# A change to a kernel

A Trainium2 kernel in raw Bass. Each change is traced through the code before it is run; then its result is given, and at the end why.

## The inputs

From the reference program:

~~~python
kernel_name = 'mk_audio_tower_d1_tok_audfeat1024_r4_3d0579'
~~~

The reference program's inputs, by name, type and shape:

~~~text
x: float32 [32, 128, 375]
L0_tok_W: float32 [256, 128]
L0_tok_b: float32 [256]
L0_attn_wq: float32 [256, 256]
L0_attn_bq: float32 [256]
L0_attn_wk: float32 [128, 256]
L0_attn_bk: float32 [128]
L0_attn_wv: float32 [128, 256]
L0_attn_bv: float32 [128]
L0_attn_wo: float32 [256, 256]
L0_attn_bo: float32 [256]
L0_attn_ln_g: float32 [256]
L0_attn_ln_b: float32 [256]
L0_ffn_w_gate: float32 [1024, 256]
L0_ffn_w_up: float32 [1024, 256]
L0_ffn_w_down: float32 [256, 1024]
~~~

## The kernel

This version passes the check below. Parts that the changes do not touch are left out, as marked.

~~~python
import concourse.bass as bass
from concourse import mybir
from contextlib import ExitStack
FP32 = mybir.dt.float32
BF16 = mybir.dt.bfloat16
ALU = mybir.AluOpType
ACT = mybir.ActivationFunctionType
AX = mybir.AxisListType
B, C, T = 32, 128, 375
E = 256
H, HK, D = 16, 8, 16
KV = HK * D
INNER = 1024
P = 125
TILES = T // P
HALVES = E // 128
QUADS = H // 4
STEPS = QUADS * TILES
PARTS = 3
Q_BLOCKS = (0, 0, 0, 1, 1, 2)
K_BLOCKS = (0, 1, 2, 0, 1, 0)
BLOCKS = len(Q_BLOCKS)
Q_RUNS = ((0, 0, 3), (3, 1, 2), (5, 2, 1))
K_RUNS = ((0, 3), (3, 2), (5, 1))
STACK_DMAS = len(Q_RUNS) + len(K_RUNS)
ROWS = BLOCKS * D
SHIFT_ROWS = ROWS + PARTS
HH = H // 2
NJ = INNER // 128
CHUNK = 512
ALPHA = 0.1
LN_EPS = 1e-5
MIN_AMAX = 1e-5
MAX_FACTOR = 127.0 / MIN_AMAX
MAGIC = 12582912.0
VEC = {"tok_b": (0, 256), "ln_g": (256, 512), "ln_b": (512, 768), "bo": (768, 1024), "bv": (1024, 1152)}
WQ, WK, WV, WO, WG, WU, WD = range(7)
SCORES, MAXIMA, PROJECT, EMBED, OUTPUT = 0, 1, 2, 3, -1
USES = [
# ... lines 40 to 47 left out
NAME_AT = {slot: name for slot, name, _ in USES}
STAGE_OF = {name: stage for _, name, stage in USES}
def live(it, stage):
    return not isinstance(it, int) or 0 <= it + stage < B
def clear_semaphores(nc, semaphores):
    with nc.Block() as block:
        @block.sync
        def _(sp):
            for s in semaphores:
                sp.sem_clear(s)
def wait_alone(engine, semaphore, value, passed):
    engine.wait_ge(semaphore, value)
    engine.sem_inc(passed, 1)
def run_iterations(engine, iteration):
    for it in range(-EMBED, 1):
        iteration(it, it % 2)
    with engine.Fori(0, (B - EMBED - 1) // 2) as pair:
        for e in range(2):
            iteration(pair * 2 + (1 + e), (1 + e) % 2)
    for it in range(B - EMBED, B + 1):
        iteration(it, it % 2)
def prepare_weights(nc, ins, w, gu_scratch, down_scratch):
    qkv_t, wo_t, gu_t, down_t, tokw_t, vectors, qk_bias = ins
    with ExitStack() as ctx:
        sb = lambda n, s, d: ctx.enter_context(nc.sbuf_tensor(n, s, d))
        sem = lambda n: ctx.enter_context(nc.semaphore(n))
        total_ps = ctx.enter_context(nc.psum_tensor("total_ps", [128, CHUNK], FP32))
        qkv_f = sb("qkv_f", [128, HALVES, E + 2 * KV], FP32)
        wo_f = sb("wo_f", [128, HALVES, E], FP32)
        gu_f = sb("gu_f", [128, HALVES, 2 * INNER], FP32)
        down_f = sb("down_f", [128, NJ, E], FP32)
        gu_b = sb("gu_b", [128, HALVES, 2 * INNER], BF16)
        down_b = sb("down_b", [128, NJ, E], BF16)
        sums = sb("sums", [128, 7], FP32)
        inverse = sb("inverse", [128, 7], FP32)
        ones = sb("ones", [128, 128], FP32)
        loaded = [sem(f"w_loaded{i}") for i in range(4)]
        small_loaded = sem("w_small_loaded")
        ones_set = sem("w_ones_set")
        ident_zero = sem("w_ident_zero")
        constants_set = sem("w_constants_set")
        sums_ready = sem("w_sums_ready")
        ffn_saved = sem("w_ffn_saved")
        total_ready = sem("w_total_ready")
        vector_step = sem("w_vector_step")
        block = ctx.enter_context(nc.Block())
        pieces = [
            (WQ, qkv_f[:, :, 0:E], w.qkv[:, :, 0:E], E * E, 0),
            (WK, qkv_f[:, :, E:E + KV], w.qkv[:, :, E:E + KV], E * KV, 0),
            (WV, qkv_f[:, :, E + KV:E + 2 * KV], w.qkv[:, :, E + KV:E + 2 * KV], E * KV, 0),
            (WO, wo_f[:, :, :], w.wo[:, :, :], E * E, 1),
            (WG, gu_f[:, :, 0:INNER], gu_b[:, :, 0:INNER], E * INNER, 2),
            (WU, gu_f[:, :, INNER:2 * INNER], gu_b[:, :, INNER:2 * INNER], E * INNER, 2),
            (WD, down_f[:, :, :], down_b[:, :, :], E * INNER, 3),
        ]
        @block.sync
        def _(sp):
            sp.dma_start(qkv_f[:, :, :], qkv_t.rearrange("(h p) n -> p h n", p=128)).then_inc(loaded[0], 16)
            sp.dma_start(wo_f[:, :, :], wo_t.rearrange("(h p) n -> p h n", p=128)).then_inc(loaded[1], 16)
            sp.dma_start(gu_f[:, :, :], gu_t.rearrange("(h p) n -> p h n", p=128)).then_inc(loaded[2], 16)
            sp.dma_start(down_f[:, :, :], down_t.rearrange("(h p) n -> p h n", p=128)).then_inc(loaded[3], 16)
            sp.dma_start(w.tokw[:, :], tokw_t).then_inc(small_loaded, 16)
            sp.dma_start(w.vec[:, :], vectors.broadcast_to((P, vectors.shape[1]))).then_inc(small_loaded, 16)
            sp.dma_start(w.qk_bias[:, :], qk_bias).then_inc(small_loaded, 16)
            sp.wait_ge(vector_step, 5)
            sp.dma_start(gu_scratch, gu_b[:, :, :]).then_inc(ffn_saved, 16)
            sp.dma_start(down_scratch, down_b[:, :, :]).then_inc(ffn_saved, 16)
            sp.wait_ge(ffn_saved, 32)
            sp.wait_ge(small_loaded, 48)
        @block.gpsimd
        def _(pool):
            nc.gpsimd.memset(ones[:, :], 1.0).then_inc(ones_set, 1)
            nc.gpsimd.memset(w.ident[:, :], 0.0).then_inc(ident_zero, 1)
            nc.gpsimd.memset(w.ident16[:, :], 0.0).then_inc(ident_zero, 1)
            nc.gpsimd.memset(w.decay[:, :], 1.0 - ALPHA)
            nc.gpsimd.memset(w.unit_step[:, :], 1.0 / 127.0)
            nc.gpsimd.memset(w.power[:, :], -0.5).then_inc(constants_set, 1)
            pool.wait_ge(ident_zero, 2)
            for m in (w.ident, w.ident16):
                nc.gpsimd.affine_select(out=m[:, :], in_=m[:, :], compare_op=ALU.not_equal, fill=1.0, base=0,
                                        pattern=[[-1, 128]], channel_multiplier=1).then_inc(constants_set, 1)
            pool.wait_ge(constants_set, 3)
        @block.tensor
        def _(pe):
            pe.wait_ge(ones_set, 1)
            pe.wait_ge(sums_ready, 7)
            nc.tensor.matmul(total_ps[:, 0:7], ones[:, :], sums[:, :], start=True, stop=True).then_inc(total_ready, 1)
        @block.vector
        def _(dve):
            seen = set()
            for i, src, _, _, load in pieces:
                if load not in seen:
                    seen.add(load)
                    dve.wait_ge(loaded[load], 16)
                nc.vector.tensor_reduce(sums[:, i:i + 1], src, axis=AX.XY, op=ALU.add,
                                        apply_absolute_value=True).then_inc(sums_ready, 1)
            dve.wait_ge(total_ready, 1)
            for i, _, _, size, _ in pieces:
                last = nc.vector.tensor_scalar(w.scale[:, i:i + 1], total_ps[:, i:i + 1], 1.0 / size, MIN_AMAX,
                                               ALU.mult, ALU.max)
            last.then_inc(vector_step, 1)
            dve.wait_ge(vector_step, 1)
            nc.vector.tensor_scalar(w.step[:, :], w.scale[:, :], 1.0 / 127.0, None, ALU.mult)
            nc.vector.reciprocal(inverse[:, :], w.scale[:, :]).then_inc(vector_step, 1)
            dve.wait_ge(vector_step, 2)
            for i, src, _, _, _ in pieces:
                last = nc.vector.tensor_scalar(src, src, inverse[:, i:i + 1], MAGIC, ALU.mult, ALU.add)
            last.then_inc(vector_step, 1)
            dve.wait_ge(vector_step, 3)
            for i, src, _, _, _ in pieces:
                last = nc.vector.tensor_scalar(src, src, -MAGIC, -1.0, ALU.add, ALU.max)
            last.then_inc(vector_step, 1)
            dve.wait_ge(vector_step, 4)
            for i, src, dst, _, _ in pieces:
                last = nc.vector.tensor_scalar(dst, src, 1.0, None, ALU.min)
            last.then_inc(vector_step, 1)
            dve.wait_ge(vector_step, 5)
def attention_stage(nc, x, w, resid, k_scratch, q_scratch, shift_scratch):
    with ExitStack() as ctx:
        sb = lambda n, s, d: ctx.enter_context(nc.sbuf_tensor(n, s, d))
        semaphores = []
        def sem(name):
            semaphores.append(ctx.enter_context(nc.semaphore(name)))
            return semaphores[-1]
        vec = lambda n: w.vec[:, VEC[n][0]:VEC[n][1]]
        scores_ps = ctx.enter_context(nc.psum_tensor("scores_ps", [128, 2, 2, CHUNK], FP32))
        maxima_ps = ctx.enter_context(nc.psum_tensor("maxima_ps", [128, 2, CHUNK], FP32))
        heads_ps = ctx.enter_context(nc.psum_tensor("heads_ps", [128, CHUNK], FP32))
        work_ps = ctx.enter_context(nc.psum_tensor("work_ps", [128, CHUNK], FP32))
        work16_ps = work_ps[:, :].bitcast(BF16)
        q_stack = [sb(f"q_stack{p}", [SHIFT_ROWS, H, T], BF16) for p in range(2)]
        k_stack = [sb(f"k_stack{p}", [SHIFT_ROWS, HK, T], BF16) for p in range(2)]
        values = [sb(f"values{p}", [P, TILES, HK, 32], FP32) for p in range(2)]
# ... lines 181 to 215 left out
        max_taken = [sem(f"max_taken{n}") for n in range(STEPS // 2)]
        heads_done = [sem(f"heads_done{q}") for q in range(QUADS)]
        heads_copied = [sem(f"heads_copied{q}") for q in range(QUADS)]
        filled = {name: sem(f"filled_{name}") for _, name, _ in USES}
        emptied = {name: sem(f"emptied_{name}") for _, name, _ in USES}
        passed = sem("passed")
        stage_open = sem("stage_open")
        x_loaded = sem("x_loaded")
        ends_ready = sem("ends_ready")
        scanned = sem("scanned")
        average_ready = sem("average_ready")
        h_stat = sem("h_stat")
        h_centred_ready = sem("h_centred_ready")
# ... lines 229 to 247 left out
        a_affine = sem("a_affine")
        a_scaled = sem("a_scaled")
        u_squares_ready = sem("u_squares_ready")
        u_amax_ready = sem("u_amax_ready")
        a_quantised = sem("a_quantised")
        bias_added = sem("bias_added")
        clear_semaphores(nc, semaphores)
        block = ctx.enter_context(nc.Block())
        H_STEPS, A_STEPS, SPLIT_STEPS, SHIFT_STEPS = 2, 4, 4, 5
        tile_cols = lambda t: slice(P * t, P * (t + 1))
        def resid_tiles(b):
            return resid[:, bass.ds(b * TILES, TILES), :]
        def resid_tile(b, t, n=1):
            return resid[:, bass.ds(b * TILES + t, n), :]
        @block.sync
        def _(sp):
            sp.wait_ge(stage_open, 4)
            def save_shift(half, b, parity):
                wait_alone(sp, emptied[f"shift{half}"], b + 1, passed)
                if not isinstance(b, int) or b > 0:
                    wait_alone(sp, shift_loaded[half], b * 16, passed)
                sp.dma_start(shift_scratch[half], shift_t[half][:, :]).then_inc(shift_saved[half], 16)
                wait_alone(sp, shift_saved[half], b * 16 + 16, passed)
                sp.dma_start(q_stack[parity][ROWS:SHIFT_ROWS, HH * half:HH * (half + 1), :],
                             shift_scratch[half].rearrange("(p h) n -> p h n", p=PARTS)).then_inc(shift_loaded[half], 16)
            def save_parts(i, b):
                wait_alone(sp, split_step[i], b * SPLIT_STEPS + SPLIT_STEPS, passed)
                dst = k_scratch if i == 0 else q_scratch[i - 1]
                sp.dma_start(dst.rearrange("p c n -> c p n") if i else dst.rearrange("p d h n -> (d h) p n"), parts[:, i, :, :]).then_inc(parts_saved[i], 16)
            def load_stack(half, b, parity):
                wait_alone(sp, parts_saved[1 + half], b * 16 + 16, passed)
                for at, part, repeats in Q_RUNS:
                    sp.dma_start(q_stack[parity][D * at:D * (at + repeats), HH * half:HH * (half + 1), :],
                                 q_scratch[half][part].rearrange("(d h) n -> d (h n)", d=D).unsqueeze(0)
                                 .broadcast_to((repeats, D, HH * T))).then_inc(stack_loaded[half], 16)
                for at, n in K_RUNS:
                    sp.dma_start(k_stack[parity][D * at:D * (at + n), HK // 2 * half:HK // 2 * (half + 1), :],
                                 k_scratch[0:n, :, HK // 2 * half:HK // 2 * (half + 1), :].rearrange("p d h n -> p d (h n)")).then_inc(stack_loaded[half], 16)
            def iteration(it, parity):
                s, m, c, d = it + SCORES, it + MAXIMA, it + PROJECT, it + EMBED
                if live(it, EMBED):
                    if not isinstance(d, int) or d > 0:
                        wait_alone(sp, scanned, d * 2, passed)
                    sp.dma_start(x_sb[:, :], x[bass.ds(d, 1)].rearrange("a c t -> (a c) t")).then_inc(x_loaded, 16)
                if live(it, SCORES):
                    save_shift(1, s, parity)
                if live(it, MAXIMA):
                    save_parts(2, m)
                    if not isinstance(m, int) or m > 1:
                        wait_alone(sp, scores_ready[STEPS - 1], m * 2 - 2, passed)
                    load_stack(1, m, 1 - parity)
                if live(it, MAXIMA):
                    save_shift(0, m, 1 - parity)
                if live(it, PROJECT):
                    if not isinstance(c, int) or c > 0:
                        for half in range(2):
                            wait_alone(sp, stack_loaded[half], c * (STACK_DMAS * 16), passed)
                    save_parts(0, c)
                    save_parts(1, c)
                    if live(it, SCORES):
                        wait_alone(sp, scores_ready[STEPS // 2 - 1], s * 2 + 2, passed)
                    wait_alone(sp, parts_saved[0], c * 16 + 16, passed)
                    load_stack(0, c, parity)
            run_iterations(sp, iteration)
        @block.tensor
        def _(pe):
            pe.wait_ge(stage_open, 4)
            def work_bank_free(name, it):
                order = [u[1] for u in USES]
                at = order.index(name)
                for back in range(1, len(order) + 1):
                    earlier = order[(at - back) % len(order)]
                    b = it - (1 if back > at else 0)
                    if live(b, STAGE_OF[earlier]):
                        pe.wait_ge(emptied[earlier], b + STAGE_OF[earlier] + 1)
                        return
            def turn(dst, src, ident):
                return nc.tensor.transpose(dst, src, ident)
            def work(name, it):
# ... lines 327 to 373 left out
            def slot(i, it):
                if i in NAME_AT and live(it, STAGE_OF[NAME_AT[i]]):
                    work(NAME_AT[i], it)
# ... lines 377 to 390 left out
                                 k_stack[parity][0:ROWS, head // 2, :], start=True, stop=True)\
                    .then_inc(max_ready[n // 2], 1)
            def scores(n, k, s, parity):
                q, t = divmod(n, TILES)
                if n % (STEPS // 2) == 0 and k == 0:
                    pe.wait_ge(shift_loaded[n // (STEPS // 2)], s * 16 + 16)
                if n > 0:
                    pe.wait_ge(probs_ready[n - 1], s * 2 + (k + 1))
                elif not isinstance(s, int) or s > 0:
                    pe.wait_ge(probs_ready[STEPS - 1], s * 2 + (k - 1))
                for g in range(2):
                    last = nc.tensor.matmul(scores_ps[0:P, k, g, 0:T], k_stack[parity][:, 2 * q + k, tile_cols(t)],
                                            q_stack[parity][:, 4 * q + 2 * k + g, :], start=True, stop=True)
# ... lines 404 to 419 left out
            def iteration(it, parity):
                s, m = it + SCORES, it + MAXIMA
                for n in range(STEPS):
                    slot(2 * n, it)
                    if live(it, MAXIMA):
                        score_for_maximum(n, 0, m, 1 - parity)
                    if live(it, SCORES):
                        scores(n, 0, s, parity)
                    if live(it, MAXIMA):
                        score_for_maximum(n, 1, m, 1 - parity)
                    if live(it, SCORES):
                        scores(n, 1, s, parity)
                    slot(2 * n + 1, it)
                    if live(it, MAXIMA):
                        score_for_maximum(n, 2, m, 1 - parity)
                    if n > 0 and live(it, SCORES):
                        weigh_values(n - 1, s, parity)
                    if n == 0 and live(it, OUTPUT):
                        weigh_values(STEPS - 1, it + OUTPUT, 1 - parity)
                    if live(it, MAXIMA):
                        score_for_maximum(n, 3, m, 1 - parity)
            run_iterations(pe, iteration)
        @block.scalar
        def _(act):
            def exps(n, k, s):
                act.wait_ge(scores_ready[n], s * 2 + (k + 1))
                nc.scalar.activation(probs[:, n % TILES, 2 * k:2 * k + 2, :], scores_ps[0:P, k, :, 0:T], ACT.Exp,
                                     scale=float(D) ** -0.5).then_inc(probs_ready[n], 1)
            def copy_heads(q, b):
                act.wait_ge(heads_done[q], b + 1)
                if q == 0 and (not isinstance(b, int) or b > 0):
                    act.wait_ge(filled["back2"], b)
# ... lines 452 to 480 left out
            def centre(tiles, src, dst, negmean, done):
                for t in tiles:
                    nc.scalar.activation(dst(t), src(t), ACT.Identity, bias=negmean[:, t:t + 1]).then_inc(done, 1)
            def squares(tiles, src, out, junk, done):
                for t in tiles:
                    nc.scalar.activation(junk[:, t, :], src[:, t, :], ACT.Square, accum_out=out[:, t:t + 1])\
                        .then_inc(done, 1)
            def centre_heads(t, o):
                act.wait_ge(a_stat, o * TILES + t + 1)
                centre([t], lambda t: attn[:, t, :], lambda t: attn[:, t, :], a_negmean, a_centred_ready)
            def square_heads(t, o):
                act.wait_ge(a_centred_ready, o * TILES + t + 1)
                squares([t], attn, a_squares, square_junk[0], a_squares_ready)
            def centre_tokens(t, d):
                if t == 0:
                    wait_alone(act, h_stat, d + 1, passed)
                    if not isinstance(d, int) or d > 0:
                        wait_alone(act, filled["x1"], d, passed)
                centre([t], lambda t: resid_tile(d, t).rearrange("p a e -> p (a e)"),
                       lambda t: h_centred[:, t, :], h_negmean, h_centred_ready)
            def square_tokens(t, d):
                act.wait_ge(h_centred_ready, d * TILES + t + 1)
                squares([t], h_centred, h_squares, square_junk[2], h_squares_ready)
            def square_affine(t, o):
                if t == 0:
                    act.wait_ge(a_affine, o + 1)
                squares([t], attn, u_squares, square_junk[1], u_squares_ready)
            extras = {
# ... lines 509 to 522 left out
            def do_extras(n, k, it):
                for work, which, stage in extras.get((n, k), ()):
                    if live(it, stage):
                        work(which, it + stage)
# ... lines 527 to 530 left out
            def iteration(it, parity):
                for n in range(STEPS):
                    slot(2 * n, it)
                    if live(it, SCORES):
                        exps(n, 0, it + SCORES)
                    do_extras(n, 0, it)
                    slot(2 * n + 1, it)
                    if live(it, SCORES):
                        exps(n, 1, it + SCORES)
                    do_extras(n, 1, it)
            run_iterations(act, iteration)
        @block.vector
        def _(dve):
            for p in range(2):
                nc.vector.memset(k_stack[p][ROWS:SHIFT_ROWS, :, :], 1.0).then_inc(stage_open, 1)
                nc.vector.memset(values[p][:, :, :, D + 1:32], 0.0)
                nc.vector.memset(values[p][:, :, :, D:D + 1], 1.0).then_inc(stage_open, 1)
            def maximum(n, u, m):
                q, t = divmod(n, TILES)
                if n % (STEPS // 2) == 0 and u == 0 and (not isinstance(m, int) or m > 0):
                    dve.wait_ge(shift_step[n // (STEPS // 2)], m * SHIFT_STEPS)
                dve.wait_ge(max_ready[n // 2], m * 8 + (4 * (n % 2) + u + 1))
                head = 4 * q + u
                nc.vector.tensor_reduce(maxima[:, t, head:head + 1], maxima_ps[0:P, u % 2, 0:T], axis=AX.X, op=ALU.max)\
                    .then_inc(max_taken[n // 2], 1)
            def scan(direction, d):
                decay = w.decay[:, :].broadcast_to((C, T))
                if direction == 0:
# ... lines 559 to 565 left out
                    nc.vector.tensor_tensor_scan(average[:, :], decay, x_sb[:, :], initial=x_ends[:, 0:1],
                                                 op0=ALU.mult, op1=ALU.add).then_inc(scanned, 1)
                else:
                    nc.vector.tensor_tensor_scan(backward[:, :][:, ::-1], decay, x_sb[:, :][:, ::-1],
                                                 initial=x_ends[:, 1:2], op0=ALU.mult, op1=ALU.add).then_inc(scanned, 1)
            def embed(name, d):
                if name == "tok01" and (not isinstance(d, int) or d > 0):
# ... lines 573 to 579 left out
                if name == "tok2":
                    dve.wait_ge(emptied[name], d + 1)
                    nc.vector.tensor_scalar(h_negmean[:, :], h_sum[:, :], -1.0 / E, None, ALU.mult).then_inc(h_stat, 1)
            def take_heads(t, o):
                name = f"back{t}"
                heads = work_ps[0:P, :].rearrange("p (h c) -> p h c", c=32)
                dve.wait_ge(filled[name], o + 1)
                if t == 0 and (not isinstance(o, int) or o > 0):
                    dve.wait_ge(filled["a1"], o)
                nc.vector.reciprocal(sum_inverse[:, :], heads[:, :, D]).then_inc(inverse_ready, 1)
                dve.wait_ge(inverse_ready, o * TILES + (t + 1))
                nc.vector.scalar_tensor_tensor(
                    out=attn[:, t, :].rearrange("p (h c) -> p h c", c=D), in0=heads[:, :, 0:D], scalar=1.0,
                    in1=sum_inverse[:, :].unsqueeze(2).broadcast_to((P, H, D)), op0=ALU.mult, op1=ALU.mult,
                    accum_out=a_sum[:, t:t + 1]).then_inc(emptied[name], 1)
                dve.wait_ge(emptied[name], o + 1)
                nc.vector.tensor_scalar(a_negmean[:, t:t + 1], a_sum[:, t:t + 1], -1.0 / E, None, ALU.mult)\
# ... lines 597 to 649 left out
            def head_factors(_, o):
                dve.wait_ge(a_step, o * A_STEPS + A_STEPS)
                scale_factors(a_small, a_small[:, 3, :], u_amax, out_scale[:, :, :], w.step[0:P, WO:WO + 1], a_scaled, o)
# ... lines 653 to 672 left out
            def iteration(it, parity):
                for n in range(STEPS):
                    slot(2 * n, it)
                    for u in range(4):
                        if u == 2:
                            slot(2 * n + 1, it)
                        if live(it, MAXIMA):
                            maximum(n, u, it + MAXIMA)
                        for work, which, stage in extras.get((n, u), ()):
                            if live(it, stage):
                                work(which, it + stage)
            run_iterations(dve, iteration)
        @block.gpsimd
        def _(pool):
            ts, tt = nc.gpsimd.tensor_scalar, nc.gpsimd.tensor_tensor
            half_power = w.power[:, :]
            def finish_values(m, parity):
                wait_alone(pool, emptied["qkv2"], m + 1, passed)
                if not isinstance(m, int) or m > 1:
                    wait_alone(pool, heads_done[QUADS - 1], m - 1, passed)
                heads = values[parity][:, :, :, 0:D]
                ts(heads, qkv_tokens[:, :, E + KV:E + 2 * KV].rearrange("p t (h d) -> p t h d", d=D),
                   w.scale[0:P, WV:WV + 1], 0.0, ALU.mult, ALU.add).then_inc(v_scaled, 1)
                wait_alone(pool, v_scaled, m + 1, passed)
                tt(heads, heads,
                   vec("bv").rearrange("p (h d) -> p h d", d=D).unsqueeze(1).broadcast_to((P, TILES, HK, D)),
                   ALU.add).then_inc(v_ready, 1)
            def split_shift(half, b):
                step = lambda k: b * SHIFT_STEPS + k
# ... lines 702 to 704 left out
                if not isinstance(b, int) or b > 0:
                    wait_alone(pool, filled[f"shift{half}"], b, passed)
                ts(shift_rest[:, :, :], maxima[:, :, HH * half:HH * (half + 1)], -1.0, 0.0, ALU.mult, ALU.add).then_inc(done, 1)
                wait_alone(pool, done, step(1), passed)
                ts(part(0), shift_rest[:, :, :], 1.0, 0.0, ALU.mult, ALU.add).then_inc(done, 1)
                wait_alone(pool, done, step(2), passed)
                tt(shift_rest[:, :, :], shift_rest[:, :, :], part(0), ALU.subtract).then_inc(done, 1)
                wait_alone(pool, done, step(3), passed)
                ts(part(1), shift_rest[:, :, :], 1.0, 0.0, ALU.mult, ALU.add).then_inc(done, 1)
                wait_alone(pool, done, step(4), passed)
                tt(part(2), shift_rest[:, :, :], part(1), ALU.subtract).then_inc(done, 1)
            def split_parts(i, b):
                name = ("kT", "q0T", "q1T")[i]
                step = lambda k: b * SPLIT_STEPS + k
                wait_alone(pool, emptied[name], b + 1, passed)
                if not isinstance(b, int) or b > 0:
                    wait_alone(pool, parts_saved[i], b * 16, passed)
                ts(parts[:, i, 0, :], channels[:, i, :], 1.0, 0.0, ALU.mult, ALU.add).then_inc(split_step[i], 1)
                wait_alone(pool, split_step[i], step(1), passed)
                tt(channels[:, i, :], channels[:, i, :], parts[:, i, 0, :], ALU.subtract).then_inc(split_step[i], 1)
                wait_alone(pool, split_step[i], step(2), passed)
                ts(parts[:, i, 1, :], channels[:, i, :], 1.0, 0.0, ALU.mult, ALU.add).then_inc(split_step[i], 1)
                wait_alone(pool, split_step[i], step(3), passed)
                tt(parts[:, i, 2, :], channels[:, i, :], parts[:, i, 1, :], ALU.subtract).then_inc(split_step[i], 1)
# ... lines 729 to 758 left out
            def iteration(it, parity):
                o, s, m, c, d = it + OUTPUT, it + SCORES, it + MAXIMA, it + PROJECT, it + EMBED
                if live(it, SCORES):
                    split_shift(1, s)
                if live(it, MAXIMA):
                    finish_values(m, 1 - parity)
                    split_parts(2, m)
                if live(it, EMBED):
                    pool.wait_ge(scanned, d * 2 + 2)
                    tt(average[:, :], average[:, :], backward[:, :], ALU.add).then_inc(average_ready, 1)
                if live(it, OUTPUT):
                    tt(resid_tiles(o), resid_tiles(o), vec("bo").unsqueeze(1).broadcast_to((P, TILES, E)),
                       ALU.add).then_inc(bias_added, 1)
                    gain_of_norm(o)
                if live(it, PROJECT):
                    split_parts(0, c)
                if live(it, OUTPUT):
                    add_norm_bias(o)
                if live(it, MAXIMA):
                    split_shift(0, m)
                if live(it, PROJECT):
                    split_parts(1, c)
                if live(it, OUTPUT):
                    gain_of_heads(o)
                    quantise_heads(o)
                if live(it, EMBED):
                    gain_of_tokens(d)
                    quantise_tokens(d)
            run_iterations(pool, iteration)
def feed_forward_stage(nc, w, resid, gu_scratch, down_scratch, out):
    with ExitStack() as ctx:
        sb = lambda n, s, d: ctx.enter_context(nc.sbuf_tensor(n, s, d))
        semaphores = []
        def sem(name):
            semaphores.append(ctx.enter_context(nc.semaphore(name)))
            return semaphores[-1]
        gate_up_ps = ctx.enter_context(nc.psum_tensor("gate_up_ps", [128, 2, 2, CHUNK], FP32))
        turned_ps = ctx.enter_context(nc.psum_tensor("turned_ps", [128, 2, CHUNK], FP32))
        x_ps = ctx.enter_context(nc.psum_tensor("x_ps", [128, CHUNK], FP32))
        down_ps = ctx.enter_context(nc.psum_tensor("down_ps", [128, CHUNK], FP32))
# ... lines 799 to 844 left out
        block = ctx.enter_context(nc.Block())
        FINISH, GATE, TURN, NORM = -1, 0, 1, 2
        tile_cols = lambda t: slice(P * t, P * (t + 1))
        later = lambda b: not isinstance(b, int) or b > 0
        def resid_tile(b, t):
            return resid[:, bass.ds(b * TILES + t, 1), :].rearrange("p a e -> p (a e)")
# ... lines 851 to 858 left out
        def finishing(t, it):
            return (it, 0) if t == 2 else (it - 1, t + 1)
        @block.sync
        def _(sp):
            def iteration(it, parity):
                if live(it, FINISH):
                    b = it + FINISH
                    wait_alone(sp, result_ready, b * TILES + TILES, passed)
                    sp.dma_start(out[bass.ds(b, 1)].rearrange("a (t p) e -> p (a t) e", p=P), result[:, :, :])\
                        .then_inc(saved, 16)
            sp.dma_start(gu[:, :, :], gu_scratch).then_inc(weights_loaded, 16)
            sp.dma_start(down_w[:, :, :], down_scratch).then_inc(weights_loaded, 16)
            run(sp, iteration)
            sp.wait_ge(saved, 16 * B)
        @block.tensor
        def _(pe):
            def gate_up(b, t, c, parity):
                if c == 0 and t == 0:
                    pe.wait_ge(x_copied, b * 2 + 2)
                before = 2 * t + c - 1
                if t > 0 or later(b):
                    pe.wait_ge(silu_ready, b * 6 + before)
                    pe.wait_ge(product_ready, b * 6 + before)
                for which in range(2):
                    for half in range(HALVES):
                        c0 = which * INNER + c * CHUNK
                        last = nc.tensor.matmul(gate_up_ps[0:P, c, which, :], x_ints_t[parity][:, half, tile_cols(t)],
                                                gu[:, half, c0:c0 + CHUNK], start=(half == 0), stop=(half == HALVES - 1))
                last.then_inc(gate_up_ready, 1)
            def turn_product(b, t):
                pe.wait_ge(product_quantised, b * TILES + (t + 1))
                if t > 0 or later(b):
                    pe.wait_ge(copied, b * TILES + t)
                for i in range(2):
                    for j in range(NJ // 2):
                        c0 = 128 * (NJ // 2 * i + j)
                        last = nc.tensor.transpose(turned_ps[:, i, P * j:P * (j + 1)], product_ints[:, t, c0:c0 + 128],
                                                   w.ident[0:P, 0:P])
                last.then_inc(turned, 1)
            def down(b, t):
                pe.wait_ge(copied, b * TILES + (t + 1))
                if t > 0 or later(b):
                    pe.wait_ge(result_ready, b * TILES + t)
                for j in range(NJ):
                    last = nc.tensor.matmul(down_ps[0:P, 0:E], product_t[:, j, :], down_w[:, j, :],
                                            start=(j == 0), stop=(j == NJ - 1))
                last.then_inc(down_ready, 1)
            def turn_x(half, b):
                if half == 0:
                    pe.wait_ge(x_quantised, b + 1)
                    if later(b):
                        pe.wait_ge(x_copied, b * 2)
                else:
                    pe.wait_ge(x_copied, b * 2 + 1)
                for t in range(TILES):
                    last = nc.tensor.transpose(x_ps[:, tile_cols(t)], x_ints[:, t, 128 * half:128 * (half + 1)],
                                               w.ident[0:P, 0:P])
                last.then_inc(x_turned, 1)
            def iteration(it, parity):
                for t in range(TILES):
                    fb, ft = finishing(t, it)
                    if live(fb, 0):
                        turn_product(fb, ft)
                    if t == TILES - 1 and live(it, TURN):
                        turn_x(0, it + TURN)
                    if live(it, GATE):
                        gate_up(it, t, 0, parity)
                    if live(it, GATE):
                        gate_up(it, t, 1, parity)
                    if t == TILES - 1 and live(it, TURN):
                        turn_x(1, it + TURN)
                    if live(fb, 0):
                        down(fb, ft)
            pe.wait_ge(weights_loaded, 32)
            run(pe, iteration)
        @block.scalar
        def _(act):
            def gate(b, t, c, parity):
                act.wait_ge(gate_up_ready, b * 6 + (2 * t + c + 1))
                if c == 0 and t == 0:
                    act.wait_ge(scales_ready, b + 1)
                if t > 0 or later(b):
                    act.wait_ge(product_ready, b * 6 + (2 * t + c - 1))
                nc.scalar.activation(silu[:, c, :], gate_up_ps[0:P, c, 0, :], ACT.Silu,
                                     scale=gate_up_scale[parity][:, 0, t:t + 1]).then_inc(silu_ready, 1)
            def copy_turned(b, t):
                act.wait_ge(turned, b * TILES + (t + 1))
                if t > 0 or later(b):
                    act.wait_ge(down_ready, b * TILES + t)
                nc.scalar.activation(product_t[:, :, :].rearrange("p (i j) n -> p i (j n)", i=2),
                                     turned_ps[:, :, 0:P * NJ // 2], ACT.Copy, bias=-MAGIC).then_inc(copied, 1)
            def copy_x(half, b, parity):
                act.wait_ge(x_turned, b * 2 + (half + 1))
                nc.scalar.activation(x_ints_t[parity][:, half, :], x_ps[:, 0:T], ACT.Copy, bias=-MAGIC)\
                    .then_inc(x_copied, 1)
            def norm(t, b):
                if t == 0:
                    if later(b):
                        wait_alone(act, negmean_ready, b, passed)
                    for i in range(TILES):
                        last = nc.scalar.activation(junk[0][:, i, :], resid_tile(b, i), ACT.Copy, accum_out=x_sum[:, i:i + 1])
                    last.then_inc(sum_ready, 1)
                elif t == 1:
                    wait_alone(act, negmean_ready, b + 1, passed)
                    if later(b):
                        wait_alone(act, x_quantised, b, passed)
                    for i in range(TILES):
                        last = nc.scalar.activation(x_centred[:, i, :], resid_tile(b, i), ACT.Identity,
                                                    bias=x_negmean[:, i:i + 1])
                    last.then_inc(centred_ready, 1)
                else:
                    act.wait_ge(centred_ready, b + 1)
                    for i in range(TILES):
                        last = nc.scalar.activation(junk[1][:, i, :], x_centred[:, i, :], ACT.Square,
                                                    accum_out=x_squares[:, i:i + 1])
                    last.then_inc(squares_ready, 1)
            def iteration(it, parity):
                for t in range(TILES):
                    fb, ft = finishing(t, it)
                    if live(fb, 0):
                        copy_turned(fb, ft)
                    if t == TILES - 1 and live(it, TURN):
                        copy_x(0, it + TURN, 1 - parity)
                    if live(it, GATE):
                        gate(it, t, 0, parity)
                    if live(it, GATE):
                        gate(it, t, 1, parity)
                    if t == TILES - 1 and live(it, TURN):
                        copy_x(1, it + TURN, 1 - parity)
                    if live(it, NORM):
                        norm(t, it + NORM)
            run(act, iteration)
# ... lines 991 to 1048 left out
            def iteration(it, parity):
                for t in range(TILES):
                    fb, ft = finishing(t, it)
                    if live(it, GATE):
                        multiply(it, t, 0, parity)
                        multiply(it, t, 1, parity)
                    if live(fb, 0):
                        finish(fb, ft)
                    if live(it, GATE):
                        largest(it, t)
                    if live(it, NORM):
                        norm(t, it + NORM)
                    if t == 0 and live(it, TURN):
                        scale_x(it + TURN, 1 - parity)
            run(dve, iteration)
        @block.gpsimd
        def _(pool):
            ts, tt = nc.gpsimd.tensor_scalar, nc.gpsimd.tensor_tensor
            def quantise_product(b, t):
                wait_alone(pool, product_step, b * 6 + (2 * t + 2), passed)
                if later(b):
                    wait_alone(pool, turned, b * TILES + (t - 2), passed)
                ts(product_ints[:, t, :], product[:, t, :], product_small[:, 1, t:t + 1], MAGIC, ALU.mult, ALU.add)\
                    .then_inc(product_quantised, 1)
            def gain_of_x(b):
                wait_alone(pool, squares_ready, b + 1, passed)
                ts(x_small[:, 0, :], x_squares[:, :], 1.0 / E, LN_EPS, ALU.mult, ALU.add).then_inc(x_step, 1)
                pool.wait_ge(x_step, b * 2 + 1)
                tt(x_small[:, 1, :], x_small[:, 0, :], w.power[:, :], ALU.pow).then_inc(x_step, 1)
            def quantise_x(b):
                wait_alone(pool, factor_ready, b * 2 + 2, passed)
                if later(b):
                    wait_alone(pool, x_turned, b * 2, passed)
                for t in range(TILES):
                    last = ts(x_ints[:, t, :], x_centred[:, t, :], x_small[:, 5, t:t + 1], MAGIC, ALU.mult, ALU.add)
                last.then_inc(x_quantised, 1)
            def iteration(it, parity):
                for t in range(TILES):
                    if live(it, GATE):
                        quantise_product(it, t)
                    if t == 0 and live(it, TURN):
                        quantise_x(it + TURN)
                if live(it, NORM):
                    gain_of_x(it + NORM)
            run(pool, iteration)
class Weights:
    pass
def audio_tower_kernel(nc, x, tokw_t, qkv_t, wo_t, gu_t, down_t, vectors, qk_bias, out):
    w = Weights()
    k_scratch = nc.dram_tensor("k_scratch", (PARTS, D, HK, T), BF16, kind="Internal").ap()
    q_scratch = nc.dram_tensor("q_scratch", (2, PARTS, E // 2, T), BF16, kind="Internal").ap()
    shift_scratch = nc.dram_tensor("shift_scratch", (2, PARTS * HH, T), BF16, kind="Internal").ap()
    gu_scratch = nc.dram_tensor("gu_scratch", (128, HALVES, 2 * INNER), BF16, kind="Internal").ap()
    down_scratch = nc.dram_tensor("down_scratch", (128, NJ, E), BF16, kind="Internal").ap()
    with ExitStack() as ctx:
        sb = lambda n, s, d: ctx.enter_context(nc.sbuf_tensor(n, s, d))
# ... lines 1105 to 1108 left out
        w.qk_bias = sb("w_qk_bias", [128, 3], FP32)
        w.scale = sb("w_scale", [128, 7], FP32)
        w.step = sb("w_step", [128, 7], FP32)
        w.ident = sb("w_ident", [128, 128], FP32)
        w.ident16 = sb("w_ident16", [128, 128], BF16)
        w.unit_step = sb("w_unit_step", [128, 1], FP32)
        w.decay = sb("w_decay", [C, 1], FP32)
        w.power = sb("w_power", [P, TILES], FP32)
        resid = sb("resid", [P, B * TILES, E], FP32)
        prepare_weights(nc, (qkv_t, wo_t, gu_t, down_t, tokw_t, vectors, qk_bias), w, gu_scratch, down_scratch)
        attention_stage(nc, x, w, resid, k_scratch, q_scratch, shift_scratch)
        feed_forward_stage(nc, w, resid, gu_scratch, down_scratch, out)
def kernel(**inputs):
    import numpy as np
    import concourse.bacc as bacc
    from concourse.bass_utils import run_bass_kernel_spmd
    a = {k: np.asarray(v) for k, v in inputs.items()}
    g = lambda n: a["L0_attn_" + n]
    by_channel = lambda m: m.reshape((-1, HH, D) + m.shape[1:]).swapaxes(1, 2).reshape(m.shape)
    row = lambda *xs: np.ascontiguousarray(np.concatenate(xs)[None, :])
    arrays = {
        "x": np.ascontiguousarray(a["x"]),
        "tokw_t": np.ascontiguousarray(a["L0_tok_W"].T),
        "qkv_t": np.ascontiguousarray(np.concatenate([by_channel(g("wq")), by_channel(g("wk")), g("wv")]).T),
        "wo_t": np.ascontiguousarray(g("wo").T),
        "gu_t": np.ascontiguousarray(np.concatenate([a["L0_ffn_w_gate"], a["L0_ffn_w_up"]]).T),
        "down_t": np.ascontiguousarray(a["L0_ffn_w_down"].T),
        "vectors": row(a["L0_tok_b"], g("ln_g"), g("ln_b"), g("bo"), g("bv")),
        "qk_bias": np.ascontiguousarray(np.concatenate([by_channel(g("bk")), by_channel(g("bq"))]).reshape(3, 128).T),
    }
    nc = bacc.Bacc("TRN2", target_bir_lowering=False, num_devices=1)
    args = [nc.dram_tensor(n, v.shape, mybir.dt.from_np(v.dtype), kind="ExternalInput").ap() for n, v in arrays.items()]
    out = nc.dram_tensor("out", (B, T, E), FP32, kind="ExternalOutput").ap()
    audio_tower_kernel(nc, *args, out)
    result = run_bass_kernel_spmd(nc, [arrays], core_ids=[0])
    return result.results[0]["out"]
~~~

## The check

Each version is built for the chip and then run in the instruction-level simulator with its race detector on. The run must end, and the outputs must be finite and agree with the reference within bounds. A version can fail by a data race, a semaphore race, a deadlock, NaN or inf, wrong values, a read of memory that it has not written, or a refusal by the build. The simulator fills memory that was never written with NaN and refuses most reads of bytes that still belong to an earlier tile. The race detector takes semaphore waits and drains, with what follows from them, as order. Queue order serves between TensorE's matmuls and transposes, except in the row-tile case below; on another engine it does not order a compute instruction's write after an earlier compute instruction's read, whatever the distance. It also counts as data races, when nothing orders them, two engines on one PSUM bank and 32-partition quadrant, reads included; two matmuls from different row tiles of one tiling mode into one bank and quadrant; and two Pool instructions in which different Q7 cores both read or both write the same 16 partitions, the cores being counted from each operand's start partition. A wait on an engine's compute instruction covers its earlier compute instructions. Most reads of SBUF or PSUM bytes last written under another tensor's name are refused, padding included.

## Change 1, to the kernel above

~~~diff
--- before.py
+++ after.py
@@ -66,11 +66,10 @@
             iteration(pair * 2 + (1 + e), (1 + e) % 2)
     for it in range(B - EMBED, B + 1):
         iteration(it, it % 2)
-def prepare_weights(nc, ins, w, gu_scratch, down_scratch):
+def prepare_weights(nc, ins, w, gu_scratch, down_scratch, sem):
     qkv_t, wo_t, gu_t, down_t, tokw_t, vectors, qk_bias = ins
     with ExitStack() as ctx:
         sb = lambda n, s, d: ctx.enter_context(nc.sbuf_tensor(n, s, d))
-        sem = lambda n: ctx.enter_context(nc.semaphore(n))
         total_ps = ctx.enter_context(nc.psum_tensor("total_ps", [128, CHUNK], FP32))
         qkv_f = sb("qkv_f", [128, HALVES, E + 2 * KV], FP32)
         wo_f = sb("wo_f", [128, HALVES, E], FP32)
@@ -79,6 +78,7 @@
         gu_b = sb("gu_b", [128, HALVES, 2 * INNER], BF16)
         down_b = sb("down_b", [128, NJ, E], BF16)
         sums = sb("sums", [128, 7], FP32)
+        half_sums = sb("half_sums", [128, 4], FP32)
         inverse = sb("inverse", [128, 7], FP32)
         ones = sb("ones", [128, 128], FP32)
         loaded = [sem(f"w_loaded{i}") for i in range(4)]
@@ -87,6 +87,11 @@
         ident_zero = sem("w_ident_zero")
         constants_set = sem("w_constants_set")
         sums_ready = sem("w_sums_ready")
+        halves_ready = sem("w_halves_ready")
+        big_clipped = sem("w_big_clipped")
+        big_step = sem("w_big_step")
+        down_step = sem("w_down_step")
+        big_done = sem("w_big_done")
         ffn_saved = sem("w_ffn_saved")
         total_ready = sem("w_total_ready")
         vector_step = sem("w_vector_step")
@@ -100,6 +105,8 @@
             (WU, gu_f[:, :, INNER:2 * INNER], gu_b[:, :, INNER:2 * INNER], E * INNER, 2),
             (WD, down_f[:, :, :], down_b[:, :, :], E * INNER, 3),
         ]
+        src_of = {i: src for i, src, _, _, _ in pieces}
+        dst_of = {i: dst for i, _, dst, _, _ in pieces}
         @block.sync
         def _(sp):
             sp.dma_start(qkv_f[:, :, :], qkv_t.rearrange("(h p) n -> p h n", p=128)).then_inc(loaded[0], 16)
@@ -109,8 +116,9 @@
             sp.dma_start(w.tokw[:, :], tokw_t).then_inc(small_loaded, 16)
             sp.dma_start(w.vec[:, :], vectors.broadcast_to((P, vectors.shape[1]))).then_inc(small_loaded, 16)
             sp.dma_start(w.qk_bias[:, :], qk_bias).then_inc(small_loaded, 16)
-            sp.wait_ge(vector_step, 5)
+            sp.wait_ge(big_done, 2)
             sp.dma_start(gu_scratch, gu_b[:, :, :]).then_inc(ffn_saved, 16)
+            sp.wait_ge(big_done, 3)
             sp.dma_start(down_scratch, down_b[:, :, :]).then_inc(ffn_saved, 16)
             sp.wait_ge(ffn_saved, 32)
             sp.wait_ge(small_loaded, 48)
@@ -127,11 +135,30 @@
                 nc.gpsimd.affine_select(out=m[:, :], in_=m[:, :], compare_op=ALU.not_equal, fill=1.0, base=0,
                                         pattern=[[-1, 128]], channel_multiplier=1).then_inc(constants_set, 1)
             pool.wait_ge(constants_set, 3)
+            pool.wait_ge(vector_step, 2)
+            nc.gpsimd.tensor_scalar(src_of[WD], src_of[WD], inverse[:, WD:WD + 1], 1.0, ALU.mult, ALU.min)\
+                .then_inc(down_step, 1)
+            pool.wait_ge(down_step, 1)
+            nc.gpsimd.tensor_scalar(src_of[WD], src_of[WD], -1.0, MAGIC, ALU.max, ALU.add).then_inc(down_step, 1)
         @block.tensor
         def _(pe):
             pe.wait_ge(ones_set, 1)
             pe.wait_ge(sums_ready, 7)
             nc.tensor.matmul(total_ps[:, 0:7], ones[:, :], sums[:, :], start=True, stop=True).then_inc(total_ready, 1)
+        @block.scalar
+        def _(act):
+            for i, src, _, _, load in pieces:
+                if i in (WU, WD):
+                    act.wait_ge(loaded[load], 16)
+                    for h in range(2):
+                        part = src[:, h * src.shape[1] // 2:(h + 1) * src.shape[1] // 2, :]
+                        nc.scalar.activation(dst_of[i][:, h * src.shape[1] // 2:(h + 1) * src.shape[1] // 2, :], part,
+                                             ACT.Abs, accum_out=half_sums[:, 2 * (i - WU) + h:2 * (i - WU) + h + 1])\
+                            .then_inc(halves_ready, 1)
+            for i, engine_steps, value in ((WG, big_step, 1), (WU, big_step, 2), (WD, down_step, 2)):
+                act.wait_ge(engine_steps, value)
+                nc.scalar.activation(dst_of[i], src_of[i], ACT.Copy, bias=-MAGIC).then_inc(big_done, 1)
+            act.wait_ge(big_done, 3)
         @block.vector
         def _(dve):
             seen = set()
@@ -139,36 +166,42 @@
                 if load not in seen:
                     seen.add(load)
                     dve.wait_ge(loaded[load], 16)
-                nc.vector.tensor_reduce(sums[:, i:i + 1], src, axis=AX.XY, op=ALU.add,
-                                        apply_absolute_value=True).then_inc(sums_ready, 1)
+                if i not in (WU, WD):
+                    nc.vector.tensor_reduce(sums[:, i:i + 1], src, axis=AX.XY, op=ALU.add,
+                                            apply_absolute_value=True).then_inc(sums_ready, 1)
+            dve.wait_ge(halves_ready, 4)
+            nc.vector.tensor_tensor(sums[:, WU:WD + 1], half_sums[:, 0:4:2], half_sums[:, 1:4:2], ALU.add)\
+                .then_inc(sums_ready, 2)
             dve.wait_ge(total_ready, 1)
             for i, _, _, size, _ in pieces:
                 last = nc.vector.tensor_scalar(w.scale[:, i:i + 1], total_ps[:, i:i + 1], 1.0 / size, MIN_AMAX,
                                                ALU.mult, ALU.max)
             last.then_inc(vector_step, 1)
             dve.wait_ge(vector_step, 1)
+            nc.vector.reciprocal(inverse[:, :], w.scale[:, :]).then_inc(vector_step, 1)
             nc.vector.tensor_scalar(w.step[:, :], w.scale[:, :], 1.0 / 127.0, None, ALU.mult)
-            nc.vector.reciprocal(inverse[:, :], w.scale[:, :]).then_inc(vector_step, 1)
             dve.wait_ge(vector_step, 2)
-            for i, src, _, _, _ in pieces:
-                last = nc.vector.tensor_scalar(src, src, inverse[:, i:i + 1], MAGIC, ALU.mult, ALU.add)
+            for i in (WG, WU):
+                nc.vector.tensor_scalar(src_of[i], src_of[i], inverse[:, i:i + 1], 1.0, ALU.mult, ALU.min)\
+                    .then_inc(big_clipped, 1)
+                dve.wait_ge(big_clipped, i - WG + 1)
+                nc.vector.tensor_scalar(src_of[i], src_of[i], -1.0, MAGIC, ALU.max, ALU.add).then_inc(big_step, 1)
+            small = (WQ, WK, WV, WO)
+            for i in small:
+                last = nc.vector.tensor_scalar(src_of[i], src_of[i], inverse[:, i:i + 1], 1.0, ALU.mult, ALU.min)
             last.then_inc(vector_step, 1)
             dve.wait_ge(vector_step, 3)
-            for i, src, _, _, _ in pieces:
-                last = nc.vector.tensor_scalar(src, src, -MAGIC, -1.0, ALU.add, ALU.max)
+            for i in small:
+                last = nc.vector.tensor_scalar(src_of[i], src_of[i], -1.0, MAGIC, ALU.max, ALU.add)
             last.then_inc(vector_step, 1)
             dve.wait_ge(vector_step, 4)
-            for i, src, dst, _, _ in pieces:
-                last = nc.vector.tensor_scalar(dst, src, 1.0, None, ALU.min)
+            for i in small:
+                last = nc.vector.tensor_scalar(dst_of[i], src_of[i], -MAGIC, None, ALU.add)
             last.then_inc(vector_step, 1)
             dve.wait_ge(vector_step, 5)
-def attention_stage(nc, x, w, resid, k_scratch, q_scratch, shift_scratch):
+def attention_stage(nc, x, w, resid, k_scratch, q_scratch, shift_scratch, sem):
     with ExitStack() as ctx:
         sb = lambda n, s, d: ctx.enter_context(nc.sbuf_tensor(n, s, d))
-        semaphores = []
-        def sem(name):
-            semaphores.append(ctx.enter_context(nc.semaphore(name)))
-            return semaphores[-1]
         vec = lambda n: w.vec[:, VEC[n][0]:VEC[n][1]]
         scores_ps = ctx.enter_context(nc.psum_tensor("scores_ps", [128, 2, 2, CHUNK], FP32))
         maxima_ps = ctx.enter_context(nc.psum_tensor("maxima_ps", [128, 2, CHUNK], FP32))
@@ -219,7 +252,8 @@
         filled = {name: sem(f"filled_{name}") for _, name, _ in USES}
         emptied = {name: sem(f"emptied_{name}") for _, name, _ in USES}
         passed = sem("passed")
-        stage_open = sem("stage_open")
+        rows_of_ones = sem("rows_of_ones")
+        values_open = sem("values_open")
         x_loaded = sem("x_loaded")
         ends_ready = sem("ends_ready")
         scanned = sem("scanned")
@@ -251,7 +285,6 @@
         u_amax_ready = sem("u_amax_ready")
         a_quantised = sem("a_quantised")
         bias_added = sem("bias_added")
-        clear_semaphores(nc, semaphores)
         block = ctx.enter_context(nc.Block())
         H_STEPS, A_STEPS, SPLIT_STEPS, SHIFT_STEPS = 2, 4, 4, 5
         tile_cols = lambda t: slice(P * t, P * (t + 1))
@@ -261,7 +294,6 @@
             return resid[:, bass.ds(b * TILES + t, n), :]
         @block.sync
         def _(sp):
-            sp.wait_ge(stage_open, 4)
             def save_shift(half, b, parity):
                 wait_alone(sp, emptied[f"shift{half}"], b + 1, passed)
                 if not isinstance(b, int) or b > 0:
@@ -311,7 +343,6 @@
             run_iterations(sp, iteration)
         @block.tensor
         def _(pe):
-            pe.wait_ge(stage_open, 4)
             def work_bank_free(name, it):
                 order = [u[1] for u in USES]
                 at = order.index(name)
@@ -394,6 +425,9 @@
                 q, t = divmod(n, TILES)
                 if n % (STEPS // 2) == 0 and k == 0:
                     pe.wait_ge(shift_loaded[n // (STEPS // 2)], s * 16 + 16)
+                if isinstance(s, int) and s == 0 and n == 0:
+                    pe.wait_ge(rows_of_ones, 2)
+                    pe.wait_ge(values_open, 2)
                 if n > 0:
                     pe.wait_ge(probs_ready[n - 1], s * 2 + (k + 1))
                 elif not isinstance(s, int) or s > 0:
@@ -542,9 +576,8 @@
         @block.vector
         def _(dve):
             for p in range(2):
-                nc.vector.memset(k_stack[p][ROWS:SHIFT_ROWS, :, :], 1.0).then_inc(stage_open, 1)
                 nc.vector.memset(values[p][:, :, :, D + 1:32], 0.0)
-                nc.vector.memset(values[p][:, :, :, D:D + 1], 1.0).then_inc(stage_open, 1)
+                nc.vector.memset(values[p][:, :, :, D:D + 1], 1.0).then_inc(values_open, 1)
             def maximum(n, u, m):
                 q, t = divmod(n, TILES)
                 if n % (STEPS // 2) == 0 and u == 0 and (not isinstance(m, int) or m > 0):
@@ -686,6 +719,9 @@
         def _(pool):
             ts, tt = nc.gpsimd.tensor_scalar, nc.gpsimd.tensor_tensor
             half_power = w.power[:, :]
+            for p in range(2):
+                nc.gpsimd.memset(k_stack[p][ROWS:SHIFT_ROWS, :, :], 1.0).then_inc(rows_of_ones, 1)
+            pool.wait_ge(rows_of_ones, 2)
             def finish_values(m, parity):
                 wait_alone(pool, emptied["qkv2"], m + 1, passed)
                 if not isinstance(m, int) or m > 1:
@@ -1115,8 +1151,10 @@
         w.decay = sb("w_decay", [C, 1], FP32)
         w.power = sb("w_power", [P, TILES], FP32)
         resid = sb("resid", [P, B * TILES, E], FP32)
-        prepare_weights(nc, (qkv_t, wo_t, gu_t, down_t, tokw_t, vectors, qk_bias), w, gu_scratch, down_scratch)
-        attention_stage(nc, x, w, resid, k_scratch, q_scratch, shift_scratch)
+        with ExitStack() as first_stages:
+            sem = lambda n: first_stages.enter_context(nc.semaphore(n))
+            prepare_weights(nc, (qkv_t, wo_t, gu_t, down_t, tokw_t, vectors, qk_bias), w, gu_scratch, down_scratch, sem)
+            attention_stage(nc, x, w, resid, k_scratch, q_scratch, shift_scratch, sem)
         feed_forward_stage(nc, w, resid, gu_scratch, down_scratch, out)
 def kernel(**inputs):
     import numpy as np
~~~

### Trace

1. The hunks, in order.
 - `prepare_weights` takes `sem` from its caller and loses its own.
 - New SBUF tensor `half_sums` [128, 4] FP32; new semaphores `w_halves_ready`, `w_big_clipped`, `w_big_step`, `w_down_step`, `w_big_done`.
 - `src_of` and `dst_of` dictionaries.
 - SP waits on `big_done` 2, then 3, instead of `vector_step` 5.
 - Pool clips and rounds WD in place after `vector_step` 2.
 - A new scalar block: absolute sums of WU and WD, then bf16 copies of WG, WU, WD.
 - Vector: sums of five pieces, one add of halves, reciprocal moved ahead of `w.step`, clip before rounding.
 - Attention: `clear_semaphores` and `stage_open` go; `rows_of_ones` (Pool) and `values_open` (Vector) come; PE waits for them in `scores`.
 - The caller holds one semaphore stack over both first stages.

2. Sums. Are the half columns right? WU=5, WD=6, so `2 * (i - WU) + h` gives columns 0, 1 for WU and 2, 3 for WD. For WU `src.shape[1]` is 2, so the slices are 0:1 and 1:2; for WD it is 8, so 0:4 and 4:8. `half_sums[:, 0:4:2]` is columns 0, 2 and `1:4:2` is 1, 3; their sum lands in `sums[:, 5:7]` as WU, WD. All four columns are written before the read, by `dve.wait_ge(halves_ready, 4)`. The Trainium skill's table page says the accumulator adds fp32 results along the free dim, so the bf16 output does not round the sum.

3. `sums_ready`: five reduces add 1 each (WQ, WK, WV, WO, WG), the add gives 2, total 7, and PE waits for 7. All increments come from Vector. Is an increment of 2 legal on a compute instruction? The overview speaks of compute increments by 1, but gives no refusal of 2; nothing printed rejects it, so a small doubt stays on the builder.

4. Junk writes of ACT. Abs writes `gu_b` upper half and `down_b`; later Copy writes the same bytes. Is that write after write ordered? Copy of WU waits `big_step` 2, which follows Vector's `total_ready`, which follows `sums_ready` 7, which follows `halves_ready` 4, hence all four Abs. Copy of WD waits `down_step` 2, after Pool's `vector_step` 2, on the same chain. Both are closed. Copy of WG writes bytes not written before.

5. In-place changes after reads. Vector writes WU and Pool writes WD after ACT's Abs reads: the same `halves_ready` chain. Vector writes WQ to WG after its own reduces: `dve.wait_ge(total_ready, 1)` follows PE's wait for 7, so the reads are complete. Vector works on WU while ACT copies WG: columns 0:1024 against 1024:2048 of `gu_f`, disjoint.

6. Vector's pairs. WG: first op raises `big_clipped` to 1, wait is `i - WG + 1` = 1, second op raises `big_step` to 1. WU: 2 and 2. Small pieces: `vector_step` 3, wait, 4, wait, 5, wait. Pool: `down_step` 1, wait, then 2. No read follows an unawaited write.

7. Reciprocal order. Does `vector_step` 2 still cover `inverse`? The increment sits on the reciprocal, so yes. `w.step` comes after that increment; is it complete at the block's end? The final `dve.wait_ge(vector_step, 5)` waits on later Vector instructions, which covers it.

8. Values. Old: round(s·inv) then clip to [-1, 1]. New: clip, then add MAGIC (rounds to an integer), then subtract MAGIC. Rounding is monotone and the bounds are integers, so the results agree. For the large pieces ACT's Copy with `bias=-MAGIC` subtracts in fp32 exactly and -1, 0, 1 fit bf16. Sum order differs in the last bits only.

9. SP. `big_done` counts 1 (WG), 2 (WU), 3 (WD), all from ACT in order. The `gu_b` store waits for 2 and the `down_b` store for 3. The end waits 32 and 48 stand.

10. Block ends. Pool's last tensor_scalar has no wait on Pool. ACT waits `down_step` 2 for it and then `big_done` 3 before leaving the block. The block's end has to join the engines, since the old clearing block had work on SP only and every engine relied on it afterwards. The next stage's reuse of the freed bytes is thereby ordered.

11. Semaphores without clearing. The attention stage's names now come from numbers never released by `prepare_weights`, so they hold no stale counts. The two stages together hold about 17 plus, by the printed lists, some 110 to 150, of the 256 on the core, of which some are reserved. The feed-forward stage reuses released numbers; its own clearing lies in lines left out, and its code is unchanged.

12. Rows of ones. Pool writes `k_stack[p][96:99]` for p = 0, 1. Cores are counted from the start partition, so core 0 writes partitions 96 to 98, while later full-height instructions use core 6 there. Is that a Pool race? `pool.wait_ge(rows_of_ones, 2)` follows at once. Against Pool's work on `down_f` before it, step 10 orders them. SP's stack loads write rows 0 to 95 only, and shift loads write `q_stack`, so no DMA overlaps.

13. Readers of the ones. `score_for_maximum` reads `k_stack[parity][0:ROWS, ...]`, rows 0:96. `scores` reads all 99 rows, first at it=0, s=0, a plain int in `range(-EMBED, 1)`, so the branch `s == 0 and n == 0` is traced before the first matmul. It waits for 2 and 2, so both parities are covered for every later s, the loop's included.

14. `values`. Vector's second `values_open` increment covers all four memsets. The first `weigh_values(0, 0, ...)` comes after `scores(0, ...)` on PE. Pool's `finish_values` writes columns 0:16, the memsets write 16:32, so the bytes are disjoint and no wait is owed; Pool never waited for `stage_open` either.

15. What did SP's `stage_open` wait protect beyond this? Its first DMAs write `x_sb`, the parts and rows 0:96 of the stacks, none written by a memset. PE's early `work` bodies are left out, but the memsets touch only `values` and the ones rows.

16. Deadlock. ACT waits for Vector and Pool; Vector waits for ACT's Abs, which depend only on loads; PE waits for Pool's early memset of `ones`. No cycle forms. In attention the Pool memsets come before any wait.

17. Weighing. No fault is found. The riskiest new access is the read of rows 96:99 of `k_stack` by `scores`, closed by `pe.wait_ge(rows_of_ones, 2)`. The remaining doubt is the builder's view of the increment of 2 and the semaphore total. The forecast is a pass.

Verdict before the run: it passes the check (chance of passing: 83 in 100).

### Result

The version passed the check.

## Why change 1 passed

A near version failed with a data race:

~~~text
RaceCondition: Serialization hazard (Pool instruction with Q7 core 0 writing SBUF partitions 96-111 then Pool instruction with Q7 core 6 writing SBUF partitions 96-111): the earlier instruction is Pool instruction #16 and engine Pool is only synchronized with Pool instructions through #15 when the current instruction issues; two Q7 cores both reading, or both writing, the same 16 SBUF partitions at the same time can corrupt data and hang the Pool engine (seen on trn2 hardware). Make the Pool engine wait for the earlier instruction's completion before it issues the current one.
Earlier instruction:
[cut]
~~~

From that version to this one:

~~~diff
--- before.py
+++ after.py
@@ -253,5 +253,6 @@
         emptied = {name: sem(f"emptied_{name}") for _, name, _ in USES}
         passed = sem("passed")
-        stage_open = sem("stage_open")
+        rows_of_ones = sem("rows_of_ones")
+        values_open = sem("values_open")
         x_loaded = sem("x_loaded")
         ends_ready = sem("ends_ready")
@@ -426,5 +427,6 @@
                     pe.wait_ge(shift_loaded[n // (STEPS // 2)], s * 16 + 16)
                 if isinstance(s, int) and s == 0 and n == 0:
-                    pe.wait_ge(stage_open, 4)
+                    pe.wait_ge(rows_of_ones, 2)
+                    pe.wait_ge(values_open, 2)
                 if n > 0:
                     pe.wait_ge(probs_ready[n - 1], s * 2 + (k + 1))
@@ -574,4 +576,7 @@
         @block.vector
         def _(dve):
+            for p in range(2):
+                nc.vector.memset(values[p][:, :, :, D + 1:32], 0.0)
+                nc.vector.memset(values[p][:, :, :, D:D + 1], 1.0).then_inc(values_open, 1)
             def maximum(n, u, m):
                 q, t = divmod(n, TILES)
@@ -716,7 +721,6 @@
             half_power = w.power[:, :]
             for p in range(2):
-                nc.gpsimd.memset(k_stack[p][ROWS:SHIFT_ROWS, :, :], 1.0).then_inc(stage_open, 1)
-                nc.gpsimd.memset(values[p][:, :, :, D + 1:32], 0.0)
-                nc.gpsimd.memset(values[p][:, :, :, D:D + 1], 1.0).then_inc(stage_open, 1)
+                nc.gpsimd.memset(k_stack[p][ROWS:SHIFT_ROWS, :, :], 1.0).then_inc(rows_of_ones, 1)
+            pool.wait_ge(rows_of_ones, 2)
             def finish_values(m, parity):
                 wait_alone(pool, emptied["qkv2"], m + 1, passed)
~~~

The weakest place is Pool's memset of `k_stack[p][ROWS:SHIFT_ROWS, :, :]`, partitions 96 to 98. By the check, cores are counted from each operand's start partition, so Q7 core 0 writes there, while an instruction starting at partition 0 uses core 6 for 96-111. The deciding rule comes from the message: two cores must not both write the same 16 partitions unless Pool waits for the earlier instruction. The Trainium skill's GPSIMD page agrees that consecutive Pool instructions are no barrier between cores.

In the near version Pool followed that memset with `nc.gpsimd.memset(values[p][:, :, :, D + 1:32], 0.0)`, which starts at partition 0, with no wait between. The cut message names cores 0 and 6 on 96-111; that this is the pair is likely, and which `p` is not named. Here the `values` memsets are on Vector. The two remaining Pool memsets both use core 0, and `pool.wait_ge(rows_of_ones, 2)` precedes every later Pool instruction of the stage, the first printed one to run being `tt(average[:, :], average[:, :], backward[:, :], ALU.add)` on 128 partitions. A version with the memsets moved but without that wait: not run. In the kernel before change 1 all these memsets were Vector's, so no Q7 core took part.

On a chip. No chip run of this version is shown, and a pass in the simulator leaves that open.

The trace in hindsight. Step 12 decided it: it named core 0 on partitions 96 to 98, core 6 for full-height instructions, and the wait that follows at once. Step 17 ranked PE's read of rows 96:99 as riskiest instead of that Pool pair.

Step 15 is false in "Its first DMAs write `x_sb`, the parts": `save_parts` reads `parts` and writes `k_scratch` or `q_scratch`. No conclusion depends on it.

The pass settles for the build the increment of 2 in step 3 and the semaphore total in step 11, whose "110 to 150" was an estimate over left-out lines. Step 10's join at the block's end was inferred; the pass supports it. Step 11 on feed-forward clearing and step 15 on the `work` bodies rested on left-out lines.

To carry over. When a memset moves to Pool, list the start partition of each operand and of its Pool neighbours; where different Q7 cores then write the same 16 partitions, look for a Pool wait on the earlier instruction between them.
